# A change to a kernel

A Trainium2 kernel in raw Bass. Each change is traced through the code before it is run; then its result is given, and at the end why.

## The inputs

From the reference program:

~~~python
kernel_name = 'mk_sandwich_d1_jaxref_r8_29bc3e'
~~~

The reference program's inputs, by name, type and shape:

~~~text
L0_attn_hidden_states: float32 [2, 1024, 512]
L0_attn_w_in: float32 [1284, 512]
L0_attn_conv_w: float32 [768, 4]
L0_attn_conv_b: float32 [768]
L0_attn_A_log: float32 [4]
L0_attn_D: float32 [4]
L0_attn_dt_bias: float32 [4]
L0_attn_w_out: float32 [512, 512]
L0_attn_ln1_w: float32 [512]
L0_attn_ln2_w: float32 [512]
L0_attn_gate_w: float32 [1792, 512]
L0_attn_up_w: float32 [1792, 512]
L0_attn_down_w: float32 [512, 1792]
L0_ffn_lora_A: float32 [8, 16, 512]
L0_ffn_lora_B: float32 [8, 512, 16]
L0_ffn_W: float32 [512, 512]
L0_ffn_bias: float32 [512]
L0_ffn_lora_weights: float32 [8]
~~~

## The kernel

This version passes the check below. Parts that the changes do not touch are left out, as marked.

~~~python
from contextlib import ExitStack
import concourse.bass as bass
from concourse import mybir
F32 = mybir.dt.float32
F32R = mybir.dt.float32r
ALU = mybir.AluOpType
ACT = mybir.ActivationFunctionType
P = 128
EPS = 1e-5
BATCH, SEQ, D_MODEL = 2, 1024, 512
HEADS, STATE, TAPS = 4, 128, 4
D_INNER = 512
# ... lines 13 to 17 left out
TILES = 4
BT = TILES * P
BLOCKS = BATCH * SEQ // BT
CPB = TILES // BATCH
CW = CPB * P
FT = INTER // P
ORDER = [b * CPB + c for c in range(CPB) for b in range(BATCH)]
CONV = 2 + HEADS
# ... lines 26 to 30 left out
IN_AT = [[9, 10], [0, 1, 2], [3, 4, 5], [6, 7, 8]]
CONV_AT = [[], [1], [2, 3, 4], [5, 6]]
# ... lines 33 to 35 left out
        self.sem = ctx.enter_context(nc.semaphore(name))
        self.per = per
        self.base = SEED if seeded else 0
    def at(self, block, n=None):
        return (block + self.base) * self.per + (self.per if n is None else n)
# ... lines 41 to 50 left out
def state_space_phase(nc, x, w_in, w_out, conv_w, conv_b, a_log, d_skip, dt_bias, ln1, h_scratch):
    with ExitStack() as ctx:
        def sb(name, shape, dt=F32):
            return ctx.enter_context(nc.sbuf_tensor(name, shape, dt))
# ... lines 55 to 64 left out
        raw = sb("raw", [P, CONV, BATCH, TAPS - 1 + CW])
        CX = CONV * BT
# ... lines 67 to 85 left out
        s_hi, s_lo = sb("s_hi", [P, 2, HEADS, P], F32R), sb("s_lo", [P, 2, HEADS, P], F32R)
        y32 = sb("y32", [P, HEADS, P])
        y_hi, y_lo = sb("y_hi", [P, HEADS, P], F32R), sb("y_lo", [P, HEADS, P], F32R)
        ident, upper = sb("ident", [P, P]), sb("upper", [P, P])
        after_f, ones_f = xb32[:, 0, :], xb32[:, 1, :]
        after, ones = sb("after", [P, P], F32R), sb("ones", [P, P], F32R)
        ln1_sb, cw_sb, cb_sb = sb("ln1_sb", [P, KD]), sb("cw_sb", [P, CONV, TAPS]), sb("cb_sb", [P, CONV])
        head_sb = sb("head_sb", [P, 3, HEADS])
        neg_a = sb("neg_a", [P, HEADS])
# ... lines 95 to 101 stand in the diff
        dtraw = sb("dtraw", [P, TILES, 2 * HEADS])
        dtt = sb("dtt", [P, 8, DH])
        dtv, a_hi, a_lo = sb("dtv", [P, DH]), sb("a_hi", [P, DH], F32R), sb("a_lo", [P, DH])
        wd = sb("wd", [P, HEADS])
        p_in = [psum("p_in0"), psum("p_in1")]
        p_tr, p_d, p_s, p_y, p_st, p_o = (psum(n) for n in ("p_tr", "p_d", "p_s", "p_y", "p_st", "p_o"))
        ln1_in, par_in, wout_in = (sig(n, 1, False) for n in ("ln1_in", "par_in", "wout_in"))
        win_in = [sig(f"win_in{k}", 1, False) for k in range(KD)]
        x_in = sig("x_in", 32, False)
# ... lines 111 to 117 left out
        dve = {n: sig(n, per) for n, per in dict(
            bn_made=TILES, mean_var=TILES, normed=TILES, zt_lo_made=TILES, tap=4 * CONV, hist=1,
            dt_abs=1, dt_step=14, dt_tail=4, dt_ready=1, xb_copied=4, xb_lo_made=4, wd_made=4, xs_made=4,
            t1=4, t2=4, att_made=4, s_lo_made=4, s_updated=4, y_gated=4, y_lo_made=4, xhat=4, h_made=4).items()}
        act = {n: sig(n, per) for n, per in dict(
            zt_hi_made=TILES, in_out=NG, silu_made=CONV, dt_exp=1, dec_made=4, ecs_made=4, c_hi_made=4, b_hi_made=4,
            xb_hi_made=4, att_hi_made=4, cp_hi_made=4, xs_hi_made=4, s_hi_made=4, y_hi_made=4).items()}
        pool = {n: sig(n, per) for n, per in dict(
            ln_step=11, ln_scale=1, r_made=4, mdt_made=4, c_lo_made=4, b_lo_made=4, att_lo_made=4, cp_made=4,
# ... lines 127 to 132 left out
        def cxs(i, first, count):
            return cx[:, bass.ds((i % 2) * CX + first, count)]
# ... lines 135 to 147 left out
        def _(sp):
# ... lines 149 to 168 left out
            sp.dma_start(cw_sb[:], conv_w).then_inc(par_in.sem, 16)
            sp.dma_start(cb_sb[:], conv_b).then_inc(par_in.sem, 16)
            for n, src in enumerate((a_log, d_skip, dt_bias)):
                sp.dma_start(head_sb[:, n, :], src).then_inc(par_in.sem, 16)
# ... lines 173 to 176 left out
            def body(i, first, more):
                if more:
                    sp.wait_ge(s["zt_ps"].sem, s["zt_ps"].at(i))
                    load_x(i + 1)
                if not first:
                    for q in range(1, TILES):
                        store_and_load(i - 1, q)
                if more:
# ... lines 185 to 195 left out
        def _(t):
            for v in pe.values():
                v.seed(t)
            def turn(j):
                for u in range(TILES):
                    t.wait_ge(s["normed"].sem, s["normed"].at(j, u + 1))
                    if u == 0:
                        t.wait_ge(s["in_out"].sem, s["in_out"].at(j - 1))
                    if u >= 2:
                        t.wait_ge(s["zt_lo_made"].sem, s["zt_lo_made"].at(j, u - 1))
                    for k in range(KD):
                        ins = nc.tensor.transpose(p_in[u % 2][:, k * P:(k + 1) * P], xin[:, u, k * P:(k + 1) * P], ident[:, :])
                    ins.then_inc(s["zt_ps"].sem, 1)
            def project(j, groups):
                for g in groups:
# ... lines 211 to 232 left out
            def front(i, q):
# ... lines 234 to 246 left out
                t.wait_ge(s["t2"].sem, s["t2"].at(i, q))
# ... lines 248 to 253 left out
            def back(i, q):
# ... lines 255 to 274 left out
                ins.then_inc(s["y_ps"].sem, 1)
            def output(i, q):
                t.wait_ge(wo_lo_made.sem, wo_lo_made.at(0, 1))
                t.wait_ge(s["y_hi_made"].sem, s["y_hi_made"].at(i, q + 1))
                t.wait_ge(s["y_lo_made"].sem, s["y_lo_made"].at(i, q + 1))
                t.wait_ge(s["h_made"].sem, s["h_made"].at(i, q))
                n = 0
                for h in range(HEADS):
                    for l, r in split_passes(y_hi, y_lo, wo_hi, wo_lo):
# ... lines 284 to 306 stand in the diff
            t.wait_ge(wi_lo_pool.sem, wi_lo_pool.at(0, 2))
            project(0, IN_AT[1] + IN_AT[2] + IN_AT[3])
            body(0, True, True)
# ... lines 310 to 316 stand in the diff
        def _(a):
            for v in act.values():
                v.seed(a)
            def turn(j):
                for u in range(TILES):
                    a.wait_ge(s["zt_ps"].sem, s["zt_ps"].at(j, u + 1))
                    if u == 0:
                        a.wait_ge(s["in_ps"].sem, s["in_ps"].at(j - 1))
                    nc.scalar.copy(zt_hi[:, :, u * P:(u + 1) * P],
                                   p_in[u % 2][:, :].rearrange("p (k t) -> p k t", k=KD)).then_inc(s["zt_hi_made"].sem, 1)
            def evacuate(j, groups):
                for g in groups:
                    kind, _, n = IN_GROUPS[g]
                    a.wait_ge(s["in_ps"].sem, s["in_ps"].at(j, g + 1))
                    if kind == "dt":
                        a.wait_ge(s["dt_abs"].sem, s["dt_abs"].at(j - 1))
                        ins = nc.scalar.copy(dtraw[:, :, :].rearrange("p u e -> p (u e)"), p_in[g % 2][:, 0:TILES * 2 * HEADS])
                    elif kind == "conv":
                        a.wait_ge(s["hist"].sem, s["hist"].at(j - 1))
                        ins = nc.scalar.copy(raw[:, n, :, TAPS - 1:], p_in[g % 2][:, :].rearrange("p (b t) -> p b t", b=BATCH))
                    else:
                        ins = nc.scalar.activation(zs[:, bass.ds((j % 2) * ZS + n * BT, BT)], p_in[g % 2][:, :], ACT.Silu)
                    ins.then_inc(s["in_out"].sem, 1)
            def dt_exp(j):
                a.wait_ge(s["dt_abs"].sem, s["dt_abs"].at(j))
                nc.scalar.activation(dtt[:, 2, :], dtt[:, 1, :], ACT.Exp, scale=-1.0).then_inc(s["dt_exp"].sem, 1)
            def silu(j, first, count):
# ... lines 344 to 354 stand in the diff
                a.wait_ge(s["s_updated"].sem, s["s_updated"].at(i, q - 1))
                nc.scalar.copy(flat(s_hi[:, q % 2, :, :]), flat(state[:, b, :, :])).then_inc(s["s_hi_made"].sem, 1)
                a.wait_ge(s["d_ps"].sem, s["d_ps"].at(i, q + 1))
                a.wait_ge(s["t1"].sem, s["t1"].at(i, q))
                nc.scalar.activation(flat(dec[:, :, :]), p_d[:, :], ACT.Exp).then_inc(s["dec_made"].sem, 1)
                a.wait_ge(s["tr_ps"].sem, s["tr_ps"].at(i, q + 1))
                nc.scalar.copy(xb_hi[:, q % 2, :, :].rearrange("p n t -> p (n t)"), p_tr[:, 0:2 * P]).then_inc(s["xb_hi_made"].sem, 1)
                a.wait_ge(s["cs_ps"].sem, s["cs_ps"].at(i, q + 1))
                a.wait_ge(s["s_decayed"].sem, s["s_decayed"].at(i, q))
                nc.scalar.activation(flat(ecs[:, :, :]), p_d[:, :], ACT.Exp).then_inc(s["ecs_made"].sem, 1)
            def halves(i, q):
                a.wait_ge(s["xs_made"].sem, s["xs_made"].at(i, q + 1))
                a.wait_ge(s["st_ps"].sem, s["st_ps"].at(i, q))
                nc.scalar.copy(flat(xs_hi[:, :, :]), flat(xs32[:, :, :])).then_inc(s["xs_hi_made"].sem, 1)
                a.wait_ge(s["cp_made"].sem, s["cp_made"].at(i, q + 1))
                nc.scalar.copy(flat(cp_hi[:, q % 2, :, :]), flat(cp32[:, :, :])).then_inc(s["cp_hi_made"].sem, 1)
                a.wait_ge(s["att_made"].sem, s["att_made"].at(i, q + 1))
                nc.scalar.copy(flat(att_hi[:, q % 2, :, :]), flat(att32[:, :, :])).then_inc(s["att_hi_made"].sem, 1)
            def back(i, q):
# ... lines 374 to 406 stand in the diff
                back(i, 1)
                prepare(i, 3)
                if more:
                    evacuate(i + 1, IN_AT[2][1:])
            wv = cx[:, 0:KD * D_PROJ].rearrange("p (k n) -> p k n", k=KD)
            def split_w(k):
                a.wait_ge(win_scaled.sem, win_scaled.at(0, k + 1))
                nc.scalar.copy(wi_hi[:, k, :], wv[:, k, 0:NW])
                nc.scalar.copy(wdt[:, k, 0:HEADS], wv[:, k, NW:D_PROJ]).then_inc(wi_hi_made.sem, 1)
            for k in range(KD):
                split_w(k)
            turn(0)
            a.wait_ge(par_in.sem, par_in.at(0, 5 * 16))
            nc.scalar.activation(neg_a[:, :], head_sb[:, 0, :], ACT.Exp).then_inc(neg_a_made.sem, 1)
            evacuate(0, IN_AT[1][:1])
            dt_exp(0)
            evacuate(0, IN_AT[1][1:])
            evacuate(0, IN_AT[2])
# ... lines 425 to 433 stand in the diff
            body(BLOCKS - 1, False, False)
            last = BLOCKS - 1
            front(last, 3)
            halves(last, 3)
            back(last, 2)
            back(last, 3)
        @block.gpsimd
        def _(g):
# ... lines 442 to 447 left out
            nc.gpsimd.memset(mhalf[:, :], -0.5).then_inc(consts.sem, 1)
# ... lines 449 to 452 left out
                                    pattern=[[1, P]], channel_multiplier=-1).then_inc(consts.sem, 1)
            nc.gpsimd.affine_select(out=after_f, in_=after_f, compare_op=ALU.is_gt, fill=0.0, base=0,
                                    pattern=[[-1, P]], channel_multiplier=1).then_inc(mask_made.sem, 1)
            g.wait_ge(mask_made.sem, mask_made.at(0, 5))
            nc.gpsimd.tensor_copy(after[:, :], after_f).then_inc(consts.sem, 1)
            nc.gpsimd.tensor_copy(ones[:, :], ones_f).then_inc(consts.sem, 1)
            def norm_scales(j):
                g.wait_ge(s["mean_var"].sem, s["mean_var"].at(j))
# ... lines 461 to 486 stand in the diff
                if q == 0:
                    g.wait_ge(s["dt_ready"].sem, s["dt_ready"].at(i))
                g.wait_ge(s["cs_ps"].sem, s["cs_ps"].at(i, q))
                nc.gpsimd.tensor_tensor(r_hi[:, :, :], over_heads(upper[:, :]), per_head(a_hi[:, hs].bitcast(F32)), ALU.mult)
                nc.gpsimd.tensor_tensor(r_lo[:, :, :], over_heads(upper[:, :]), per_head(a_lo[:, hs]), ALU.mult)\
                    .then_inc(s["r_made"].sem, 1)
                g.wait_ge(s["t1"].sem, s["t1"].at(i, q))
                nc.gpsimd.tensor_tensor(mdt[:, :, :], over_heads(upper[:, :]), per_head(dtv[:, hs]), ALU.mult)\
# ... lines 495 to 502 left out
            def front(i, q):
# ... lines 504 to 513 left out
                                        flat(cp_hi[:, q % 2, :, :].bitcast(F32)), ALU.subtract).then_inc(s["cp_lo_made"].sem, 1)
                g.wait_ge(s["att_hi_made"].sem, s["att_hi_made"].at(i, q + 1))
                nc.gpsimd.tensor_tensor(flat(att_lo[:, q % 2, :, :]), flat(att32[:, :, :]),
                                        flat(att_hi[:, q % 2, :, :].bitcast(F32)), ALU.subtract).then_inc(s["att_lo_made"].sem, 1)
                g.wait_ge(s["s_lo_made"].sem, s["s_lo_made"].at(i, q + 1))
                decay = ecs[:, :, P - 1:P].broadcast_to([P, HEADS, P])
                nc.gpsimd.tensor_tensor(state[:, u // CPB, :, :], state[:, u // CPB, :, :], decay, ALU.mult)\
                    .then_inc(s["s_decayed"].sem, 1)
            def body(i, first, more):
# ... lines 523 to 534 stand in the diff
                prepare(i, 3)
            g.wait_ge(consts.sem, consts.at(0, 5))
            norm_scales(0)
            wv = cx[:, 0:KD * D_PROJ].rearrange("p (k n) -> p k n", k=KD)
            for k in range(1, KD, 2):
                g.wait_ge(wi_hi_made.sem, wi_hi_made.at(0, k + 1))
                nc.gpsimd.tensor_tensor(wi_lo[:, k, :], wv[:, k, 0:NW], wi_hi[:, k, :].bitcast(F32), ALU.subtract)\
                    .then_inc(wi_lo_pool.sem, 1)
            g.wait_ge(wo_hi_made.sem, wo_hi_made.at(0, 1))
            nc.gpsimd.tensor_tensor(flat(wo_lo[:, :, :]), zs[:, ZS:ZS + HEADS * D_MODEL], flat(wo_hi[:, :, :].bitcast(F32)),
                                    ALU.subtract).then_inc(wo_lo_made.sem, 1)
            prepare(0, 0)
# ... lines 547 to 550 left out
            front(BLOCKS - 1, 3)
        @block.vector
        def _(v):
            for e in dve.values():
                e.seed(v)
            def stats(j):
                v.wait_ge(x_in.sem, x_in.at(j))
                v.wait_ge(s["ln_scale"].sem, s["ln_scale"].at(j - 1))
                for u in range(TILES):
                    nc.vector.bn_stats(bn[:, u, :], xin[:, u, :]).then_inc(s["bn_made"].sem, 1)
                for u in range(TILES):
                    v.wait_ge(s["bn_made"].sem, s["bn_made"].at(j, u + 1))
                    waits_apart(v, passed_vector)
                    nc.vector.bn_aggr(mv[:, u, :], bn[:, u, :]).then_inc(s["mean_var"].sem, 1)
            def normalise(j):
                v.wait_ge(s["ln_scale"].sem, s["ln_scale"].at(j))
                for u in range(TILES):
                    nc.vector.tensor_scalar(xin[:, u, :], xin[:, u, :], lz[:, 0, u:u + 1], lz[:, 1, u:u + 1],
                                            ALU.mult, ALU.add).then_inc(s["normed"].sem, 1)
            def turn(j):
                for u in range(TILES):
                    v.wait_ge(s["zt_hi_made"].sem, s["zt_hi_made"].at(j, u + 1))
                    cols = slice(u * P, (u + 1) * P)
                    nc.vector.tensor_tensor(zt_lo[:, :, cols], p_in[u % 2][:, :].rearrange("p (k t) -> p k t", k=KD),
                                            zt_hi[:, :, cols].bitcast(F32), ALU.subtract).then_inc(s["zt_lo_made"].sem, 1)
            def convolve(j, groups):
                for g in groups:
                    n = IN_GROUPS[g][2]
                    acc = cxs(j, n * BT, BT).rearrange("p (b t) -> p b t", b=BATCH)
                    v.wait_ge(s["in_out"].sem, s["in_out"].at(j, g + 1))
                    if g == 1:
                        v.wait_ge(s["cp_made"].sem, s["cp_made"].at(j - 2))
                    waits_apart(v, passed_vector)
                    nc.vector.tensor_scalar(acc, raw[:, n, :, 0:CW], cw_sb[:, n, 0:1], cb_sb[:, n:n + 1],
                                            ALU.mult, ALU.add).then_inc(s["tap"].sem, 1)
                    for k in range(1, TAPS):
                        v.wait_ge(s["tap"].sem, s["tap"].at(j, (g - 1) * TAPS + k))
                        waits_apart(v, passed_vector)
                        nc.vector.scalar_tensor_tensor(out=acc, in0=raw[:, n, :, k:k + CW], scalar=cw_sb[:, n, k:k + 1],
                                                       in1=acc, op0=ALU.mult, op1=ALU.add).then_inc(s["tap"].sem, 1)
# ... lines 591 to 594 left out
            xd, ax, ed, t3, t4, t5, t6, t7 = (dtt[:, n, :] for n in range(8))
            dt_tail = s["dt_tail"]
            def chain(j, n, ins):
                ins.then_inc(s["dt_step"].sem, 1)
                v.wait_ge(s["dt_step"].sem, s["dt_step"].at(j, n))
            def dt_start(j):
                v.wait_ge(s["in_out"].sem, s["in_out"].at(j, 1))
                x3 = xd.rearrange("p (u h) -> p u h", u=TILES)
                bias = head_sb[:, 2:3, :].broadcast_to([P, TILES, HEADS])
                chain(j, 1, nc.vector.tensor_tensor(x3, dtraw[:, :, 0:HEADS], dtraw[:, :, HEADS:], ALU.add))
                chain(j, 2, nc.vector.tensor_tensor(x3, x3, bias, ALU.add))
                nc.vector.scalar_tensor_tensor(out=ax, in0=xd, scalar=-1.0, in1=xd, op0=ALU.mult, op1=ALU.max)\
                    .then_inc(s["dt_abs"].sem, 1)
            def dt_finish(j):
                v.wait_ge(s["dt_exp"].sem, s["dt_exp"].at(j))
                chain(j, 3, nc.vector.tensor_scalar(t3, ed, 2.0, None, ALU.add))
                chain(j, 4, nc.vector.reciprocal(t4, t3))
                chain(j, 5, nc.vector.tensor_tensor(t5, ed, t4, ALU.mult))
                chain(j, 6, nc.vector.tensor_tensor(t6, t5, t5, ALU.mult))
# ... lines 614 to 616 left out
                for c in reversed(terms[:-1]):
                    v.wait_ge(s["dt_step"].sem, s["dt_step"].at(j, n))
                    nc.vector.scalar_tensor_tensor(out=t7, in0=t7, scalar=c, in1=t6, op0=ALU.add, op1=ALU.mult)\
# ... lines 620 to 622 left out
                nc.vector.scalar_tensor_tensor(out=t7, in0=t7, scalar=1.0, in1=t5, op0=ALU.add, op1=ALU.mult)\
# ... lines 624 to 626 left out
            def dt_write(j):
                v.wait_ge(s["mdt_made"].sem, s["mdt_made"].at(j - 1))
                v.wait_ge(s["wd_made"].sem, s["wd_made"].at(j - 1))
                nc.vector.tensor_scalar(t3, xd, 0.0, None, ALU.max).then_inc(dt_tail.sem, 1)
                v.wait_ge(dt_tail.sem, dt_tail.at(j, 1))
                nc.vector.scalar_tensor_tensor(out=dtv[:, :], in0=t7, scalar=2.0, in1=t3, op0=ALU.mult, op1=ALU.add)\
                    .then_inc(dt_tail.sem, 1)
                v.wait_ge(dt_tail.sem, dt_tail.at(j, 2))
                nc.vector.scalar_tensor_tensor(
                    out=t4.rearrange("p (u h) -> p u h", u=TILES), in0=dtv[:, :].rearrange("p (u h) -> p u h", u=TILES),
                    scalar=-1.0, in1=neg_a[:, :].rearrange("p (o h) -> p o h", o=1).broadcast_to([P, TILES, HEADS]),
                    op0=ALU.mult, op1=ALU.mult).then_inc(dt_tail.sem, 1)
                v.wait_ge(dt_tail.sem, dt_tail.at(j, 3))
                nc.vector.tensor_copy(a_hi[:, :], t4).then_inc(dt_tail.sem, 1)
                v.wait_ge(dt_tail.sem, dt_tail.at(j, 4))
                nc.vector.tensor_tensor(a_lo[:, :], t4, a_hi[:, :].bitcast(F32), ALU.subtract).then_inc(s["dt_ready"].sem, 1)
# ... lines 643 to 649 stand in the diff
                nc.vector.tensor_copy(xb32[:, :, :], cxs(i, 0, 2 * BT).rearrange("p (n t) -> p n t", n=2)[:, :, u * P:(u + 1) * P])\
                    .then_inc(s["xb_copied"].sem, 1)
            def take_state(i, q):
                v.wait_ge(s["s_hi_made"].sem, s["s_hi_made"].at(i, q + 1))
                nc.vector.tensor_tensor(flat(s_lo[:, q % 2, :, :]), flat(state[:, ORDER[q] // CPB, :, :]),
                                        flat(s_hi[:, q % 2, :, :].bitcast(F32)), ALU.subtract).then_inc(s["s_lo_made"].sem, 1)
            def front(i, q):
                u = ORDER[q]
                v.wait_ge(s["xb_hi_made"].sem, s["xb_hi_made"].at(i, q + 1))
# ... lines 659 to 672 left out
                nc.vector.tensor_tensor(flat(att32[:, :, :]), flat(dec[:, :, :]), flat(mdt[:, :, :]), ALU.mult)\
                    .then_inc(s["t1"].sem, 1)
                v.wait_ge(s["t1"].sem, s["t1"].at(i, q + 1))
                v.wait_ge(s["sc_ps"].sem, s["sc_ps"].at(i, q + 1))
                nc.vector.tensor_tensor(flat(att32[:, :, :]), p_s[:, :], flat(att32[:, :, :]), ALU.mult)\
                    .then_inc(s["t2"].sem, 1)
                v.wait_ge(s["t2"].sem, s["t2"].at(i, q + 1))
                for h in range(HEADS):
                    ins = nc.vector.scalar_tensor_tensor(out=att32[:, h, :], in0=ident[:, :], scalar=head_sb[:, 1, h:h + 1],
                                                         in1=att32[:, h, :], op0=ALU.mult, op1=ALU.add)
                ins.then_inc(s["att_made"].sem, 1)
            def back(i, q):
                b = ORDER[q] // CPB
                v.wait_ge(s["st_ps"].sem, s["st_ps"].at(i, q + 1))
                v.wait_ge(s["s_decayed"].sem, s["s_decayed"].at(i, q + 1))
                sv = flat(state[:, b, :, :])
                nc.vector.tensor_tensor(sv, p_st[:, :], sv, ALU.add).then_inc(s["s_updated"].sem, 1)
                v.wait_ge(s["y_ps"].sem, s["y_ps"].at(i, q + 1))
                v.wait_ge(s["y_hi_made"].sem, s["y_hi_made"].at(i, q))
                v.wait_ge(s["y_lo_made"].sem, s["y_lo_made"].at(i, q))
                waits_apart(v, passed_vector)
                j, u = (i, ORDER[q]) if q >= 0 else (i - 1, ORDER[q + TILES])
                nc.vector.tensor_tensor(y32[:, :, :], p_y[:, :].rearrange("p (h t) -> p h t", h=HEADS), z_of(j, u), ALU.mult)\
                    .then_inc(s["y_gated"].sem, 1)
# ... lines 697 to 700 left out
            def output(i, q):
                j, n = (i, q) if q >= 0 else (i - 1, q + TILES)
                u = ORDER[n]
                v.wait_ge(xr_in[u].sem, xr_in[u].at(j))
                waits_apart(v, passed_vector)
                keep = lnk[:, bass.ds(j * 2 * TILES, 2 * TILES)]
                nc.vector.tensor_scalar(xr[:, u, :], xr[:, u, :], keep[:, u:u + 1], keep[:, TILES + u:TILES + u + 1],
                                        ALU.mult, ALU.add).then_inc(s["xhat"].sem, 1)
                v.wait_ge(s["xhat"].sem, s["xhat"].at(i, q + 1))
                v.wait_ge(s["o_ps"].sem, s["o_ps"].at(i, q + 1))
                nc.vector.tensor_tensor(xr[:, u, :], p_o[:, :], xr[:, u, :], ALU.add).then_inc(s["h_made"].sem, 1)
            def rest(i, q, before=2):
                if before:
                    back(i, q - 1)
                if before > 1:
                    output(i, q - 2)
                if before:
                    low_y(i, q - 1)
            def body(i, first, more):
                if not first:
                    take_state(i - 1, 3)
# ... lines 722 to 755 stand in the diff
            stats(0)
            v.wait_ge(ln1_in.sem, ln1_in.at(0, 16))
            wv = cx[:, 0:KD * D_PROJ].rearrange("p (k n) -> p k n", k=KD)
            def scale_w(k):
                v.wait_ge(win_in[k].sem, win_in[k].at(0, 16))
                nc.vector.tensor_scalar(wv[:, k, :], wv[:, k, :], ln1_sb[:, k:k + 1], None, ALU.mult).then_inc(win_scaled.sem, 1)
            def low_w(k):
                v.wait_ge(wi_hi_made.sem, wi_hi_made.at(0, k + 1))
                if k % 2 == 0:
                    nc.vector.tensor_tensor(wi_lo[:, k, :], wv[:, k, 0:NW], wi_hi[:, k, :].bitcast(F32), ALU.subtract)
                nc.vector.tensor_tensor(wdt[:, k, HEADS:], wv[:, k, NW:D_PROJ], wdt[:, k, 0:HEADS].bitcast(F32), ALU.subtract)\
                    .then_inc(wi_lo_made.sem, 1)
            scale_w(0)
            scale_w(1)
            low_w(0)
            scale_w(2)
            scale_w(3)
            normalise(0)
            low_w(1)
# ... lines 775 to 791 stand in the diff
            body(BLOCKS - 1, False, False)
            last = BLOCKS - 1
            take_state(last, 3)
            front(last, 3)
            rest(last, 3)
            back(last, 3)
            output(last, 2)
            low_y(last, 3)
            output(last, 3)
def mlp_phase(nc, x, ln2, gate, up, down, lora_a, lora_b, w_ffn, ffn_bias, lora_coef, h_scratch, out):
    with ExitStack() as ctx:
        def sb(name, shape, dt=F32):
            return ctx.enter_context(nc.sbuf_tensor(name, shape, dt))
# ... lines 805 to 829 left out
        mhalf = sb("mhalf2", [P, TILES])
# ... lines 831 to 836 left out
        par_in, lora_in, wt_in = (sig(n, 1, False) for n in ("par2_in", "lora_in", "wt_in"))
# ... lines 838 to 846 left out
        act = {n: sig(n, per) for n, per in dict(
            silu_made=FT, m_hi_made=FT, gu_hi_made=FT, dn_hi_made=FT, z2_hi_made=TILES, z3_hi_made=TILES).items()}
# ... lines 849 to 861 left out
        def zts(t, j, first, count):
            return t[:, bass.ds((j % 2) * ZT + first, count)]
# ... lines 864 to 871 left out
        def _(sp):
# ... lines 873 to 895 left out
            sp.dma_start(ln2_sb[:, :], ln2).then_inc(par_in.sem, 16)
# ... lines 897 to 907 left out
            def body(j, tail, more):
# ... lines 909 to 911 left out
                if more:
                    load_tile(j + 1, 0)
                for u in range(TILES):
                    if more and u + 1 < TILES:
# ... lines 916 to 929 left out
        def _(t):
# ... lines 931 to 938 left out
            def turn_z3(j, u, more):
                t.wait_ge(s["z3_made"].sem, s["z3_made"].at(j, u + 1))
                t.wait_ge(s["z3_lo_made"].sem, s["z3_lo_made"].at(j, u))
                if more:
# ... lines 943 to 976 left out
            def body(j, tail, more):
                t.wait_ge(s["z2_lo_made"].sem, s["z2_lo_made"].at(j))
                for f in range(FT):
                    t.wait_ge(s["gu_hi_made"].sem, s["gu_hi_made"].at(j, f + 1))
                    t.wait_ge(s["gu_lo_made"].sem, s["gu_lo_made"].at(j, f + 1))
                    t.wait_ge(s["silu_made"].sem, s["silu_made"].at(j, f))
# ... lines 983 to 994 left out
                    if tail and f in Z3_AT:
                        turn_z3(j - 1, Z3_AT[f], more)
                    if tail and f in F_AT:
                        linear(j - 1, F_AT[f])
                    if more and f in F_AT:
# ... lines 1000 to 1014 left out
        def _(a):
# ... lines 1016 to 1036 left out
            def body(j, tail, more):
                for f in range(FT):
                    if f < FT - 1:
                        split_gu(j, f, f + 1)
                    elif more:
# ... lines 1042 to 1045 left out
                    if more and f - 1 in F_AT:
# ... lines 1047 to 1049 left out
                    nc.scalar.activation(g32[:, :], p_g[:, :], ACT.Silu).then_inc(s["silu_made"].sem, 1)
# ... lines 1051 to 1067 left out
        def _(g):
            for v in pool.values():
                v.seed(g)
            nc.gpsimd.memset(mhalf[:, :], -0.5).then_inc(consts.sem, 1)
# ... lines 1072 to 1076 left out
            def chain(step, made, j, n0, row, cols, rms):
                mean, var = mv[:, row, cols, 0], mv[:, row, cols, 1]
                t0, t1, t2, t3 = (tmp[:, row, n, cols] for n in range(4))
                def then(n, ins):
                    ins.then_inc(step.sem, 1)
                    g.wait_ge(step.sem, step.at(j, n0 + n))
                    waits_apart(g, passed_pool)
                if rms:
                    then(1, nc.gpsimd.tensor_tensor(t0, mean, mean, ALU.mult))
                    then(2, nc.gpsimd.tensor_tensor(t1, t0, var, ALU.add))
                    then(3, nc.gpsimd.tensor_scalar(t2, t1, EPS, 1.0, ALU.add, ALU.mult))
                    nc.gpsimd.tensor_tensor(scl[:, row, 0, cols], t2, mhalf[:, cols], ALU.pow).then_inc(made.sem, 1)
                else:
                    then(1, nc.gpsimd.tensor_scalar(t2, var, EPS, 1.0, ALU.add, ALU.mult))
                    then(2, nc.gpsimd.tensor_tensor(scl[:, row, 0, cols], t2, mhalf[:, cols], ALU.pow))
                    then(3, nc.gpsimd.tensor_tensor(t0, mean, scl[:, row, 0, cols], ALU.mult))
                    nc.gpsimd.tensor_scalar(scl[:, row, 1, cols], t0, -1.0, 1.0, ALU.mult, ALU.mult).then_inc(made.sem, 1)
            def split_lo(j, n, f):
                cols = slice(f * P, (f + 1) * P)
                g.wait_ge(s["gu_hi_made"].sem, s["gu_hi_made"].at(j, n))
                for w in range(2):
                    ins = nc.gpsimd.tensor_tensor(gu_lo[:, f % 2, :, w, :], w_gu[:, :, w, cols],
                                                  gu_hi[:, f % 2, :, w, :].bitcast(F32), ALU.subtract)
                ins.then_inc(s["gu_lo_made"].sem, 1)
            def norm_h(j, u):
# ... lines 1102 to 1104 left out
                chain(s["st_h"], s["sc_h"], j, 3 * u, H, slice(u, u + 1), True)
            def end(j, u):
                g.wait_ge(s["n3_made"].sem, s["n3_made"].at(j, u + 1))
                nc.gpsimd.tensor_tensor(fo[:, :], fo[:, :], x1[:, u, :], ALU.add).then_inc(s["out_made"].sem, 1)
            def norm_3(j, u):
                g.wait_ge(s["mv_3"].sem, s["mv_3"].at(j, u + 1))
                waits_apart(g, passed_pool)
                chain(s["st_3"], s["sc_3"], j, 3 * u, N3, slice(u, u + 1), False)
            def norm_1(j):
# ... lines 1114 to 1116 left out
                chain(s["st_1"], s["sc_1"], j, 0, N1, slice(0, TILES), False)
            def first_sum(j):
                g.wait_ge(x1_in.sem, x1_in.at(j))
                for u in range(TILES):
                    g.wait_ge(s["n1_made"].sem, s["n1_made"].at(j, u + 1))
                    nc.gpsimd.tensor_tensor(x1[:, u, :], x1[:, u, :], hr[:, u, :], ALU.add).then_inc(s["x1_made"].sem, 1)
            def norm_2(j):
# ... lines 1124 to 1126 left out
                chain(s["st_2"], s["sc_2"], j, 0, N2, slice(0, TILES), False)
            def body(j, tail, more):
                for f in range(FT):
                    if f < FT - 1:
                        split_lo(j, f + 2, f + 1)
                    elif more:
# ... lines 1133 to 1144 left out
                    if more and f in Z3_AT:
# ... lines 1146 to 1163 left out
        def _(v):
            for e in dve.values():
                e.seed(v)
            def stats(src, row, u, bn_sig, mv_sig, j):
                nc.vector.bn_stats(bn[:, row, u, :], src).then_inc(bn_sig.sem, 1)
                v.wait_ge(bn_sig.sem, bn_sig.at(j, u + 1))
                waits_apart(v, passed_vector)
                nc.vector.bn_aggr(mv[:, row, u, :], bn[:, row, u, :]).then_inc(mv_sig.sem, 1)
            def scaled(dst, src, row, u):
                return nc.vector.tensor_scalar(dst, src, scl[:, row, 0, u:u + 1], scl[:, row, 1, u:u + 1], ALU.mult, ALU.add)
            def scale_weights(c):
                v.wait_ge(piece_in[c].sem, piece_in[c].at(0, 48))
                v.wait_ge(par_in.sem, par_in.at(0, 16))
# ... lines 1177 to 1184 left out
            def norm_h(j, u):
                v.wait_ge(hz_in[u % 2].sem, hz_in[u % 2].at(j, 16 * (u // 2 + 1)))
                v.wait_ge(s["sc_h"].sem, s["sc_h"].at(j - 1, u + 1))
                stats(hz[:, u % 2, :], H, u, s["bn_h"], s["mv_h"], j)
# ... lines 1189 to 1196 left out
            def sums(j):
# ... lines 1198 to 1200 left out
                for u in range(TILES):
                    nc.vector.tensor_tensor(hr[:, u, :], p_m[u][:, :], hr[:, u, :], ALU.add).then_inc(s["h2_made"].sem, 1)
            def first_stats(j):
                for u in range(TILES):
                    v.wait_ge(s["h2_made"].sem, s["h2_made"].at(j, u + 1))
                    stats(hr[:, u, :], N1, u, s["bn_1"], s["mv_1"], j)
# ... lines 1207 to 1210 left out
            def second_stats(j):
                v.wait_ge(s["sc_2"].sem, s["sc_2"].at(j - 1))
                for u in range(TILES):
                    v.wait_ge(s["x1_made"].sem, s["x1_made"].at(j, u + 1))
                    stats(x1[:, u, :], N2, u, s["bn_2"], s["mv_2"], j)
# ... lines 1216 to 1224 left out
            def linear(j, u):
                v.wait_ge(s["f_ps"].sem, s["f_ps"].at(j, u + 1))
                v.wait_ge(out_done.sem, out_done.at(j, 16 * u))
                nc.vector.tensor_tensor(fo[:, :], p_f[:, :], bias[:, :], ALU.add).then_inc(s["f_made"].sem, 1)
                v.wait_ge(s["f_made"].sem, s["f_made"].at(j, u + 1))
                v.wait_ge(s["sc_3"].sem, s["sc_3"].at(j - 1, u + 1))
                stats(fo[:, :], N3, u, s["bn_3"], s["mv_3"], j)
# ... lines 1232 to 1234 left out
            def body(j, tail, more):
                for f in range(FT):
# ... lines 1237 to 1248 left out
                    if more and f - 1 in F_AT:
                        turn_z2(j + 1, F_AT[f - 1])
                    v.wait_ge(s["u_ps"].sem, s["u_ps"].at(j, f + 1))
                    v.wait_ge(s["silu_made"].sem, s["silu_made"].at(j, f + 1))
# ... lines 1253 to 1258 left out
                    if not tail:
                        if f % PIECE == 0 and f // PIECE + 1 < PIECES:
                            scale_weights(f // PIECE + 1)
                        if f in LORA_AT:
# ... lines 1263 to 1265 left out
                            nc.vector.tensor_tensor(x1[:, k, :], p_f[:, :], x1[:, k, :], ALU.add).then_inc(lora_added.sem, 1)
# ... lines 1267 to 1279 left out
                    if more:
# ... lines 1281 to 1311 left out
def kernel(**inputs):
# ... lines 1313 to 1318 left out
    arrays = {
# ... lines 1320 to 1322 left out
        "conv_w": a["conv_w"].reshape(CONV, P, TAPS).transpose(1, 0, 2),
        "conv_b": columns(a["conv_b"], CONV),
# ... lines 1325 to 1341 left out
~~~

## The check

Each version is built for the chip and then run in the instruction-level simulator with its race detector on. The run must end, and the outputs must be finite and agree with the reference within bounds. A version can fail by a data race, a semaphore race, a deadlock, NaN or inf, wrong values, a read of memory that it has not written, or a refusal by the build. The simulator fills memory that was never written with NaN and refuses most reads of bytes that still belong to an earlier tile.

## Change 1, to the kernel above

~~~diff
--- before.py
+++ after.py
@@ -95,7 +95,7 @@
         mhalf = sb("mhalf", [P, TILES])
         bn = sb("bn", [P, TILES, 6])
         mv = sb("mv", [P, TILES, 2])
-        lt = sb("lt", [P, 6, TILES])
+        lt = sb("lt", [P, 8, TILES])
         lz = sb("lz", [P, 2, TILES])
         lnk = sb("lnk", [P, BLOCKS * 2 * TILES])
         DH = TILES * HEADS
@@ -284,23 +284,32 @@
                         ins = nc.tensor.matmul(p_o[:, :], l[:, h, :], r[:, h, :], start=(n == 0), stop=(n == 3 * HEADS - 1))
                         n += 1
                 ins.then_inc(s["o_ps"].sem, 1)
-            def step(i, q, extra=None, before=2):
-                front(i, q)
-                if before:
-                    back(i, q - 1)
-                if extra:
-                    extra()
-                if before:
-                    output(i, q - 1)
-            def turn_and_project(j, groups):
-                turn(j)
-                project(j, groups)
             def body(i, first, more):
                 if not first:
-                    step(i - 1, 3, lambda: project(i, IN_AT[3]))
-                step(i, 0, lambda: project(i, IN_AT[0]), 0 if first else 2)
-                step(i, 1, (lambda: turn_and_project(i + 1, IN_AT[1])) if more else None)
-                step(i, 2, (lambda: project(i + 1, IN_AT[2])) if more else None)
+                    front(i - 1, 3)
+                    back(i - 1, 2)
+                    project(i, IN_AT[3])
+                    output(i - 1, 2)
+                project(i, IN_AT[0][:1])
+                if not first:
+                    back(i, -1)
+                front(i, 0)
+                project(i, IN_AT[0][1:])
+                if not first:
+                    output(i, -1)
+                if more:
+                    turn(i + 1)
+                    project(i + 1, IN_AT[1][:1])
+                front(i, 1)
+                back(i, 0)
+                if more:
+                    project(i + 1, IN_AT[1][1:])
+                output(i, 0)
+                front(i, 2)
+                back(i, 1)
+                if more:
+                    project(i + 1, IN_AT[2])
+                output(i, 1)
             t.wait_ge(consts.sem, consts.at(0, 5))
             turn(0)
             t.wait_ge(wi_lo_made.sem, wi_lo_made.at(0, KD))
@@ -310,7 +319,9 @@
             with nc.tensor.Fori(1, BLOCKS - 1) as i:
                 body(i, False, True)
             body(BLOCKS - 1, False, False)
-            step(BLOCKS - 1, 3)
+            front(BLOCKS - 1, 3)
+            back(BLOCKS - 1, 2)
+            output(BLOCKS - 1, 2)
             back(BLOCKS - 1, 3)
             output(BLOCKS - 1, 3)
         @block.scalar
@@ -344,11 +355,17 @@
                 a.wait_ge(s["tap"].sem, s["tap"].at(j, TAPS * (first + count)))
                 part = cxs(j, first * BT, count * BT)
                 nc.scalar.activation(part, part, ACT.Silu).then_inc(s["silu_made"].sem, count)
-            def prepare(i, q):
+            def prepare_b(i, q):
                 a.wait_ge(s["sc_ps"].sem, s["sc_ps"].at(i, q))
                 a.wait_ge(s["xb_copied"].sem, s["xb_copied"].at(i, q + 1))
                 nc.scalar.copy(b_hi[:, :], xb32[:, 1, :]).then_inc(s["b_hi_made"].sem, 1)
+            def prepare_c(i, q):
+                if q == 0:
+                    a.wait_ge(s["silu_made"].sem, s["silu_made"].at(i))
                 nc.scalar.copy(c_hi[:, :, :], c_of(i, ORDER[q])).then_inc(s["c_hi_made"].sem, 1)
+            def prepare(i, q):
+                prepare_b(i, q)
+                prepare_c(i, q)
             def front(i, q):
                 b = ORDER[q] // CPB
                 a.wait_ge(s["y_ps"].sem, s["y_ps"].at(i, q - 1))
@@ -374,33 +391,39 @@
                 a.wait_ge(s["y_gated"].sem, s["y_gated"].at(i, q + 1))
                 a.wait_ge(s["o_ps"].sem, s["o_ps"].at(i, q))
                 nc.scalar.copy(flat(y_hi[:, :, :]), flat(y32[:, :, :])).then_inc(s["y_hi_made"].sem, 1)
+            def activate(j):
+                silu(j, 0, 4)
+                prepare_b(j, 0)
+                silu(j, 4, 1)
+                silu(j, 5, 1)
+                prepare_c(j, 0)
             def body(i, first, more):
                 if not first:
                     front(i - 1, 3)
                     halves(i - 1, 3)
+                    evacuate(i, IN_AT[3][:1])
                     back(i - 1, 2)
-                    evacuate(i, IN_AT[3])
-                    silu(i, 0, 4)
-                    silu(i, 4, 2)
-                    prepare(i, 0)
-                front(i, 0)
-                halves(i, 0)
+                    evacuate(i, IN_AT[3][1:])
+                    activate(i)
                 evacuate(i, IN_AT[0][:1])
                 if not first:
                     back(i, -1)
+                front(i, 0)
+                halves(i, 0)
                 prepare(i, 1)
                 evacuate(i, IN_AT[0][1:])
+                if more:
+                    turn(i + 1)
+                    evacuate(i + 1, IN_AT[1][:1])
                 front(i, 1)
+                if more:
+                    dt_exp(i + 1)
                 halves(i, 1)
-                if more:
-                    turn(i + 1)
                 back(i, 0)
                 prepare(i, 2)
                 if more:
-                    evacuate(i + 1, IN_AT[1])
+                    evacuate(i + 1, IN_AT[1][1:])
                 front(i, 2)
-                if more:
-                    dt_exp(i + 1)
                 halves(i, 2)
                 if more:
                     evacuate(i + 1, IN_AT[2][:1])
@@ -425,9 +448,7 @@
             a.wait_ge(wout_in.sem, wout_in.at(0, 16))
             nc.scalar.copy(flat(wo_hi[:, :, :]), zs[:, ZS:ZS + HEADS * D_MODEL]).then_inc(wo_hi_made.sem, 1)
             evacuate(0, IN_AT[3])
-            silu(0, 0, 4)
-            silu(0, 4, 2)
-            prepare(0, 0)
+            activate(0)
             body(0, True, True)
             with nc.scalar.Fori(1, BLOCKS - 1) as i:
                 body(i, False, True)
@@ -461,26 +482,33 @@
                 g.wait_ge(s["normed"].sem, s["normed"].at(j - 1))
                 waits_apart(g, passed_pool)
                 mean, var = mv[:, :, 0], mv[:, :, 1]
-                ve, rstd, t1, t2, t3, r1 = (lt[:, n, :] for n in range(6))
+                ve, rstd, t1, t2, t3, r1, m1, m2 = (lt[:, n, :] for n in range(8))
                 keep = lnk[:, bass.ds(j * 2 * TILES, 2 * TILES)]
-                step = [0]
-                def chain(ins):
-                    step[0] += 1
+                n = [0]
+                def do(ins):
+                    n[0] += 1
                     ins.then_inc(s["ln_step"].sem, 1)
-                    g.wait_ge(s["ln_step"].sem, s["ln_step"].at(j, step[0]))
+                def after_all():
+                    g.wait_ge(s["ln_step"].sem, s["ln_step"].at(j, n[0]))
                     waits_apart(g, passed_pool)
-                chain(nc.gpsimd.tensor_scalar(ve, var, EPS, 1.0, ALU.add, ALU.mult))
-                chain(nc.gpsimd.tensor_tensor(rstd, ve, mhalf[:, :], ALU.pow))
-                chain(nc.gpsimd.tensor_tensor(t1, var, rstd, ALU.mult))
-                chain(nc.gpsimd.tensor_tensor(t2, t1, rstd, ALU.mult))
-                chain(nc.gpsimd.tensor_scalar(t3, t2, EPS, 1.0, ALU.add, ALU.mult))
-                chain(nc.gpsimd.tensor_tensor(r1, t3, mhalf[:, :], ALU.pow))
-                chain(nc.gpsimd.tensor_tensor(t1, mean, rstd, ALU.mult))
-                chain(nc.gpsimd.tensor_scalar(t2, t1, -1.0, 1.0, ALU.mult, ALU.mult))
-                chain(nc.gpsimd.tensor_tensor(lz[:, 0, :], rstd, r1, ALU.mult))
-                chain(nc.gpsimd.tensor_tensor(lz[:, 1, :], t2, r1, ALU.mult))
-                chain(nc.gpsimd.tensor_copy(keep[:, 0:TILES], rstd))
-                nc.gpsimd.tensor_copy(keep[:, TILES:2 * TILES], t2).then_inc(s["ln_scale"].sem, 1)
+                do(nc.gpsimd.tensor_scalar(ve, var, EPS, 1.0, ALU.add, ALU.mult))
+                after_all()
+                do(nc.gpsimd.tensor_tensor(rstd, ve, mhalf[:, :], ALU.pow))
+                after_all()
+                do(nc.gpsimd.tensor_tensor(t1, var, rstd, ALU.mult))
+                do(nc.gpsimd.tensor_tensor(m1, mean, rstd, ALU.mult))
+                after_all()
+                do(nc.gpsimd.tensor_tensor(t2, t1, rstd, ALU.mult))
+                do(nc.gpsimd.tensor_scalar(m2, m1, -1.0, 1.0, ALU.mult, ALU.mult))
+                after_all()
+                do(nc.gpsimd.tensor_scalar(t3, t2, EPS, 1.0, ALU.add, ALU.mult))
+                do(nc.gpsimd.tensor_copy(keep[:, 0:TILES], rstd))
+                after_all()
+                do(nc.gpsimd.tensor_tensor(r1, t3, mhalf[:, :], ALU.pow))
+                do(nc.gpsimd.tensor_copy(keep[:, TILES:2 * TILES], m2))
+                after_all()
+                do(nc.gpsimd.tensor_tensor(lz[:, 0, :], rstd, r1, ALU.mult))
+                nc.gpsimd.tensor_tensor(lz[:, 1, :], m2, r1, ALU.mult).then_inc(s["ln_scale"].sem, 1)
             def prepare(i, q):
                 u = ORDER[q]
                 hs = slice(u * HEADS, (u + 1) * HEADS)
@@ -523,12 +551,10 @@
                 if not first:
                     front(i - 1, 3)
                     prepare(i, 0)
-                    if more:
-                        norm_scales(i + 1)
+                if more:
+                    norm_scales(i + 1)
                 front(i, 0)
                 prepare(i, 1)
-                if first:
-                    norm_scales(i + 1)
                 front(i, 1)
                 prepare(i, 2)
                 front(i, 2)
@@ -643,7 +669,7 @@
             def prepare(i, q):
                 u = ORDER[q]
                 if q == 0:
-                    v.wait_ge(s["silu_made"].sem, s["silu_made"].at(i))
+                    v.wait_ge(s["silu_made"].sem, s["silu_made"].at(i, 2))
                 v.wait_ge(s["tr_ps"].sem, s["tr_ps"].at(i, q))
                 v.wait_ge(s["b_lo_made"].sem, s["b_lo_made"].at(i, q))
                 waits_apart(v, passed_vector)
@@ -722,34 +748,34 @@
                     front(i - 1, 3)
                     rest(i - 1, 3)
                     dt_write(i)
-                    convolve(i, CONV_AT[3])
+                    convolve(i, CONV_AT[3][:-1])
+                    prepare(i, 0)
+                    convolve(i, CONV_AT[3][-1:])
                     keep_history(i)
-                    if more:
-                        stats(i + 1)
-                    prepare(i, 0)
                 take_state(i, 0)
+                if more:
+                    stats(i + 1)
+                if not first:
+                    rest(i, 0)
                 front(i, 0)
-                rest(i, 0, 0 if first else 2)
                 prepare(i, 1)
                 if more:
-                    if first:
-                        stats(i + 1)
                     normalise(i + 1)
                 take_state(i, 1)
+                if more:
+                    turn(i + 1)
+                    dt_start(i + 1)
                 front(i, 1)
-                if more:
-                    turn(i + 1)
                 rest(i, 1, 1 if first else 2)
                 prepare(i, 2)
                 if more:
-                    dt_start(i + 1)
+                    dt_finish(i + 1)
                     convolve(i + 1, CONV_AT[1])
                 take_state(i, 2)
                 front(i, 2)
                 rest(i, 2)
                 prepare(i, 3)
                 if more:
-                    dt_finish(i + 1)
                     convolve(i + 1, CONV_AT[2])
             nc.vector.memset(raw[:, :, :, 0:TAPS - 1], 0.0).then_inc(zeroed.sem, 1)
             nc.vector.memset(state[:, :, :, :], 0.0).then_inc(zeroed.sem, 1)
@@ -775,17 +801,18 @@
             low_w(2)
             low_w(3)
             turn(0)
+            v.wait_ge(par_in.sem, par_in.at(0, 5 * 16))
             dt_start(0)
-            v.wait_ge(par_in.sem, par_in.at(0, 5 * 16))
             v.wait_ge(neg_a_made.sem, neg_a_made.at(0, 1))
             v.wait_ge(zeroed.sem, zeroed.at(0, 2))
             v.wait_ge(wi_lo_made.sem, wi_lo_made.at(0, KD))
             v.wait_ge(wi_lo_pool.sem, wi_lo_pool.at(0, 2))
             dt_finish(0)
             dt_write(0)
-            convolve(0, range(1, 1 + CONV))
+            convolve(0, range(1, CONV))
+            prepare(0, 0)
+            convolve(0, [CONV])
             keep_history(0)
-            prepare(0, 0)
             body(0, True, True)
             with nc.vector.Fori(1, BLOCKS - 1) as i:
                 body(i, False, True)
~~~

### Trace

**Step 1. The hunks, in order.**
- `lt`: 6 to 8 rows of TILES fp32, 32 more bytes per partition.
- PE `body`: `step` is unrolled. `back(i, -1)` now precedes `front(i, 0)`; `turn(i + 1)` and group 0 of the next block precede `front(i, 1)`. This touches p_in, p_y, p_st, p_o.
- PE tail: the same calls as `step(BLOCKS - 1, 3)`.
- ACT `prepare` is split into `prepare_b` and `prepare_c`, the latter with a `silu_made` wait.
- ACT `activate` and `body`: silu in counts 4, 1, 1. `back(i, -1)` moves before `front(i, 0)`; `turn(i + 1)` and `evacuate(i + 1, IN_AT[1][:1])` move before `front(i, 1)`; `dt_exp` moves up.
- ACT startup: `activate(0)`.
- Pool `norm_scales`: new rows m1, m2 and grouped waits on `ln_step`.
- - Pool `body`: in block 0 `norm_scales(i + 1)` moves before `front(i, 0)`.
- DVE `prepare`: `silu_made.at(i, 2)`.
- DVE `body`: prepare before the last convolution; `rest(i, 0)` before `front(i, 0)`; `turn` and `dt_start` before `front(i, 1)`; `dt_finish` moves up.
- DVE startup: the `par_in` wait precedes `dt_start(0)`, and prepare precedes group 6.

**Step 2. Pool chain.** `ln_step` has per 11. The `do` calls number 1+1+2+2+2+2+1 = 11, and the twelfth instruction increments `ln_scale`. Is each operand written before it is read?
- `m1` and `t1` read `rstd` after a wait at 2.
- `t2` and `m2` follow a wait at 4.
- `t3` and the first `keep` copy follow 6.
- `r1` and the second copy follow 8, and `lz` follows 10.

Each read is closed by the `after_all()` above it. Each operand is SBUF, as GpSimd requires.

**Step 3. silu counts.** `silu_made` has per 6. ACT raises it by 4, then 1, then 1. DVE waits for base+2, which the first increment meets. `prepare` reads `cxs(i, 0, 2 * BT)`, columns of n = 0 and 1, and `silu(j, 0, 4)` covers n = 0 to 3 in one instruction. Could the interleaving lock? DVE convolves through group 5 before `prepare`; ACT needs only tap 16 for the first silu. `prepare_b` needs `xb_copied`, which DVE supplies next. Tap 20 is already coming and tap 24 follows `prepare`. No cycle here. `prepare_c` waits for all six before reading `c_of`.

**Step 4. Startup into block 0.** The `par_in` wait now precedes the read of `head_sb` in `dt_start(0)`. PE `body(0, True, True)` runs `project(0, [9])`, `front(0, 0)`, `project(0, [10])`, `turn(1)`, `project(1, [0])`, `front(0, 1)`. ACT runs `evacuate(0, [9])`, `front(0, 0)`, `halves(0, 0)`, `prepare(0, 1)`, `evacuate(0, [10])`, `turn(1)`, `evacuate(1, [0])`, `front(0, 1)`. DVE runs `take_state(0, 0)`, `stats(1)`, `front(0, 0)`, `prepare(0, 1)`, `normalise(1)`, `take_state(0, 1)`, `turn(1)`, `dt_start(1)`, `front(0, 1)`.

**Step 5. Are the three `turn(1)` calls reachable together?** PE, u = 0 and 1: `normed` arrives from DVE `normalise(1)`, and `in_out.at(0)` is met by ACT's evacuation of group 10. Both transposes land, in p_in[0] and p_in[1]. ACT copies both to `zt_hi`.

PE, u = 2: `t.wait_ge(s["zt_lo_made"].sem, s["zt_lo_made"].at(j, u - 1))` asks for at(1, 1), one `zt_lo_made` of block 1. That increment comes only from DVE `turn(1)`.

DVE has `take_state(0, 1)` in front of `turn(1)`. Its first line is `v.wait_ge(s["s_hi_made"].sem, s["s_hi_made"].at(i, q + 1))`, that is at(0, 2) = base*4 + 2. `s_hi_made` is incremented by the copy into `s_hi` inside ACT `front`, once per call. `front(0, 0)` gives +1; the second comes from `front(0, 1)`.

ACT `front(0, 1)` stands after `turn(1)` and `evacuate(1, [0])`. ACT `turn(1)` at u = 2 waits for `s["zt_ps"].at(1, 3)`, which PE issues after its own u = 2 wait.

The ring: ACT at `zt_ps` 3 waits on PE; PE waits on `zt_lo_made` 1 from DVE; DVE waits on `s_hi_made` 2 from ACT. Each queue holds its later instructions behind the wait. The Trainium skill's architecture overview has every engine run its own instruction stream and synchronise only through semaphores, so nothing jumps the wait.

**Step 6. Could another increment break the ring?** `s_hi_made` is listed once, in the `act` dictionary, and only `front` increments it. The seed is included in `at` through `base`, so it cannot supply the missing one: `take_state(0, 0)` already needs base*4 + 1 from `front(0, 0)`. `zt_lo_made` is incremented only in DVE `turn`. In the old order ACT ran `front(i, 1)` before `turn(i + 1)`, so `take_state(i, 1)` was served first. The ring stays closed.

**Step 7. The other moved call, from block 1.** ACT now runs `back(i, -1)` before `front(i, 0)`. Its wait `s["y_gated"].at(i, q + 1)` is at(1, 0), all four gates of block 0. The fourth is DVE `back(1, -1)`, inside `rest(1, 0)`, after `take_state(1, 0)`. That waits for `s_hi_made.at(1, 1)`, made by ACT `front(1, 0)`, which stands behind `back(1, -1)`. A second ring of two engines, which would also close in every later block, but block 0 stops first.

**Step 8. Anything earlier than the stop?**
- Moved `dt_exp(1)` and `dt_start(1)` lie behind the ring and are not reached.
- `norm_scales(1)` moves ahead of Pool `front(0, 0)`. It needs `mean_var` of block 1 from DVE `stats(1)`, which follows `take_state(0, 0)`; that needs only ACT `front(0, 0)`, whose s_hi copy precedes any Pool product of this step. `stats(1)` also needs `x_in`, and SP loads it after `zt_ps.at(0)`, already met. No cycle and no unordered access.
- The body of PE `front` and lines 211 to 232 are partly left out; the ring does not use them.

**Step 9. Weighing.** No race, unwritten read or illegal operand appears in the printed changes before the stop. The ring in step 5 depends on program order and counts alone, so it closes on every schedule, in block 0; the one in step 7 would follow in block 1. The forecast is a deadlock: ACT, PE and DVE wait on each other around `turn(1)` and `take_state(0, 1)`.

Verdict before the run: it deadlocks (chance of passing: 3 in 100).

### Result

The version deadlocked.

~~~text
DeadlockException: Deadlock detected!
simulate(): machine quiescent with 24 timeline(s) still parked — deadlock:
  core 0 I-1710: parked on SemWait { wait: SyncWait { sync_type: semaphore, id: 171, ant_name: Some("zt_ps"), wait_mode: sem_ge_imm, wait_value: Some(15), wait_reg: None }, receive_overhead_ns: 8 }
  core 0 I-2346: parked on SemWait { wait: SyncWait { sync_type: semaphore, id: 151, ant_name: Some("ecs_made"), wait_mode: sem_ge_imm, wait_value: Some(10), wait_reg: None }, receive_overhead_ns: 8 }
  core 0 I-2958: parked on SemWait { wait: SyncWait { sync_type: semaphore, id: 158, ant_name: Some("s_hi_made"), wait_mode: sem_ge_imm, wait_value: Some(10), wait_reg: None }, receive_overhead_ns: 7 }
[cut]
~~~

## Trying a fix

Step 5 found this fault: `zt_ps` 15 is ACT's block-1 third turn and `s_hi_made` 10 is DVE's `take_state(0, 1)`, with base 2 and per 4. `ecs_made` 10 is a likely Pool follower. Step 7's `take_state(i, 0)` ring needs the same cure.

~~~diff
--- before.py
+++ after.py
@@ -753,17 +753,17 @@
                     convolve(i, CONV_AT[3][-1:])
                     keep_history(i)
-                take_state(i, 0)
                 if more:
                     stats(i + 1)
                 if not first:
                     rest(i, 0)
+                take_state(i, 0)
                 front(i, 0)
                 prepare(i, 1)
                 if more:
                     normalise(i + 1)
-                take_state(i, 1)
                 if more:
                     turn(i + 1)
                     dt_start(i + 1)
+                take_state(i, 1)
                 front(i, 1)
                 rest(i, 1, 1 if first else 2)
~~~

DVE now serves `zt_lo_made`, and supplies the `y_gated` that ACT `back(i, -1)` needs, before either `take_state` waits on the following ACT `front`. Counts and space stay the same, and `s_hi_made` still guards each `s_lo` write. `rest(i, 0)` relies on work of the previous quarter, and its state update concerns the other batch. A race or ring through left-out waits, hidden so far by the early stop, is the remaining risk. Chance of passing: 85 in 100.

The patched version passed the check.

The pass confirms that the two moves together leave no ring and bring no race that the check finds; the patched version was not run on a chip. It shows neither move's effect alone. The patch cures the fault by order alone, with no wait loosened. It gives up early low halves: DVE's `s_lo` now stands behind `rest(i, 0)` in one quarter and behind `turn(i + 1)` and `dt_start(i + 1)` in the next.

## Why change 1 failed

The rule comes from the code's own waits: an in-order stream must not wait for an increment that its own later instructions help to bring about on another stream. Before the change, ACT ran `front(i, 1)` before `turn(i + 1)` and `front(i, 0)` before `back(i, -1)`, so both `take_state` calls were served. The Trainium skill's page on debugging hangs names unsatisfiable semaphore waits as a cause, so a chip would hang as well (not run).

The trace in hindsight. Step 5 decided it, and it holds. The doubt in step 8 about left-out parts of PE `front` and `project` is settled as far as the stop: ACT parked on the third tile of block 1, so PE had passed the first two. Step 7's second ring was not reached in the failing run; the patched version removes it by placing `take_state(i, 0)` after `rest(i, 0)`, and the pass shows that no further ring stood behind these two.

To carry over. When a change reorders calls on several engines' streams, pair each moved producer with its consumer on every other stream, and walk the new orders together with counts, looking for a wait whose increment now stands behind another wait of the same ring.
